# A change to a kernel

A Trainium2 kernel in raw Bass for eight cores. Each change is traced through the code before it is run; then its result is given, and at the end why.

## The inputs

From the reference program:

~~~python
kernel_name = 'mk_recurrent_d1_jaxref_1024_81da50'
def setup_inputs(seed: int = 0):
    np.random.seed(seed)
    _w = jnp.asarray
    def _L0_attn_setup():
        import jax, jax.numpy as jnp
        import numpy as np
        N_HEAD = 16
        LATENT = 32
        def _rotate_half(x):
            xe = x[..., ::2]
            xo = x[..., 1::2]
            return jnp.stack((-xo, xe), axis=-1).reshape(x.shape)
        def _rope_tables(T, latent_dim, dtype):
            inv_freq = 1.0 / 10000.0 ** (jnp.arange(0, latent_dim, 2, dtype=jnp.float32) / latent_dim)
            t = jnp.arange(T, dtype=jnp.float32)
            freqs = jnp.outer(t, inv_freq)
            cos = jnp.repeat(jnp.cos(freqs), 2, axis=-1)[:, :latent_dim]
            sin = jnp.repeat(jnp.sin(freqs), 2, axis=-1)[:, :latent_dim]
            return (cos.astype(dtype), sin.astype(dtype))
        key = jax.random.key(seed)
        ks = jax.random.split(key, 14)
        C = 1024
        hd = C // N_HEAD
        L = LATENT
        s = 0.02
        return {'x': jax.random.normal(ks[0], (4, 2048, C), jnp.float32), 'c_attn_w': jax.random.normal(ks[1], (3 * C, C), jnp.float32) * s, 'c_attn_b': jnp.zeros((3 * C,), jnp.float32), 'q2l_w': jax.random.normal(ks[2], (L, hd), jnp.float32) * s, 'q2l_b': jnp.zeros((L,), jnp.float32), 'kv2l_w': jax.random.normal(ks[3], (L, hd), jnp.float32) * s, 'kv2l_b': jnp.zeros((L,), jnp.float32), 'l2o_w': jax.random.normal(ks[4], (hd, L), jnp.float32) * s, 'l2o_b': jnp.zeros((hd,), jnp.float32), 'wqk_w': jax.random.normal(ks[5], (L, L), jnp.float32) * s, 'wqk_b': jnp.zeros((L,), jnp.float32), 'cproj_w': jax.random.normal(ks[6], (C, C), jnp.float32) * s, 'cproj_b': jnp.zeros((C,), jnp.float32)}
    _L0_attn_in = _L0_attn_setup()
    def _L0_ffn_setup():
        import jax, jax.numpy as jnp
        import numpy as np
        DIM = 1024
        HIDDEN = 3072
        SCALE = 1.0 / 127.0
        def _dequant(w_int, dtype):
            return w_int.astype(dtype) * jnp.asarray(SCALE, dtype)
        key = jax.random.key(seed)
        k_x, k_g, k_u, k_d = jax.random.split(key, 4)
        x = jax.random.normal(k_x, (4, 2048, DIM), dtype=jnp.float32)
        w_gate = jax.random.randint(k_g, (HIDDEN, DIM), -127, 128, dtype=jnp.int32)
        w_up = jax.random.randint(k_u, (HIDDEN, DIM), -127, 128, dtype=jnp.int32)
        w_down = jax.random.randint(k_d, (DIM, HIDDEN), -127, 128, dtype=jnp.int32)
        return {'x': x, 'w_gate': w_gate, 'w_up': w_up, 'w_down': w_down}
    _L0_ffn_in = _L0_ffn_setup()
    _d = {
        "L0_attn_x": _L0_attn_in["x"],
        "L0_attn_c_attn_w": _L0_attn_in["c_attn_w"],
        "L0_attn_c_attn_b": _L0_attn_in["c_attn_b"],
        "L0_attn_q2l_w": _L0_attn_in["q2l_w"],
        "L0_attn_q2l_b": _L0_attn_in["q2l_b"],
        "L0_attn_kv2l_w": _L0_attn_in["kv2l_w"],
        "L0_attn_kv2l_b": _L0_attn_in["kv2l_b"],
        "L0_attn_l2o_w": _L0_attn_in["l2o_w"],
        "L0_attn_l2o_b": _L0_attn_in["l2o_b"],
        "L0_attn_wqk_w": _L0_attn_in["wqk_w"],
        "L0_attn_wqk_b": _L0_attn_in["wqk_b"],
        "L0_attn_cproj_w": _L0_attn_in["cproj_w"],
        "L0_attn_cproj_b": _L0_attn_in["cproj_b"],
        "L0_ffn_w_gate": _L0_ffn_in["w_gate"],
        "L0_ffn_w_up": _L0_ffn_in["w_up"],
        "L0_ffn_w_down": _L0_ffn_in["w_down"],
    }
    _x0 = _d["L0_attn_x"]
    _d["L0_attn_x"] = jax.random.normal(jax.random.fold_in(jax.random.key(seed), 1), (8, 2048, 1024), dtype=_x0.dtype)
    del _x0
    return _d
~~~

## The kernel

This version passes the check below. Parts that the changes do not touch are left out, as marked.

~~~python
import math
import numpy as np
import ml_dtypes
import concourse.bass as bass
import concourse.mybir as mybir
from concourse.bass_utils import run_bass_kernel_spmd
from contextlib import ExitStack
F32 = mybir.dt.float32
BF16 = mybir.dt.bfloat16
I32 = mybir.dt.int32
AF = mybir.ActivationFunctionType
ALU = mybir.AluOpType
AX = mybir.AxisListType
T = 2048
C = 1024
H = 16
HD = 64
L = 32
FF = 3072
NT = T // 128
NCT = C // 128
NHT = FF // 128
S127 = 1.0 / 127.0
SCL = 1.0 / math.sqrt(L)
EPS = 1e-5
NCORES = 8
NEG = -1.0e30
def _rope_tables():
    inv = 1.0 / (10000.0 ** (np.arange(0, L, 2, dtype=np.float64) / L))
    t = np.arange(T, dtype=np.float64)
    fr = np.outer(t, inv)
    cos = np.repeat(np.cos(fr), 2, axis=-1)[:, :L]
    sin = np.repeat(np.sin(fr), 2, axis=-1)[:, :L]
    sins = sin.copy()
    sins[:, 1::2] = -sin[:, 1::2]
    return cos.T.astype(np.float32), sins.T.astype(np.float32)
CB = {}
# ... lines 38 to 42 left out
NCB = _o
CF = {"qb": (0, 1), "kb": (1, 2), "wqkb": (2, 3), "l2ob": (3, 4), "bcp": (4, 12), "eps": (12, 13)}
NCF = 13
CE = {"bq_lo": (0, 128), "bq_hi": (128, 256), "bkv_lo": (256, 384), "bkv_hi": (384, 512),
      "bqkv": (512, 536)}
NCE = 536
def _host_prep(inp):
# ... lines 50 to 60 left out
    def pair(wt):
        m = np.zeros((128, 64), dtype=f)
        m[0:64, 0:32] = wt
        m[64:128, 32:64] = wt
        return m
    bdq = pair(inp["L0_attn_q2l_w"].T)
    bdkv = pair(inp["L0_attn_kv2l_w"].T)
# ... lines 68 to 73 left out
    wqk1 = np.zeros((128, 128), dtype=f)
    wqk2 = np.zeros((128, 128), dtype=f)
    perm = np.zeros((128, 128), dtype=f)
# ... lines 77 to 95 left out
    cf[:, 0] = np.tile(inp["L0_attn_q2l_b"], 4)
    cf[:, 1] = np.tile(inp["L0_attn_kv2l_b"], 4)
    cf[:, 2] = np.tile(inp["L0_attn_wqk_b"], 4)
    cf[:, 3] = np.tile(inp["L0_attn_l2o_b"], 2)
# ... lines 100 to 110 left out
    d["cos"] = np.ascontiguousarray(np.tile(cosT, (4, 1)))
    d["sins"] = np.ascontiguousarray(np.tile(sinsT, (4, 1)))
    return d
_SHARED_SPECS = [
# ... lines 115 to 117 left out
    ("cb", [128, NCB], F32), ("cf", [128, NCF], F32), ("ce", [128, NCE], F32),
    ("cos", [128, T], F32), ("sins", [128, T], F32),
]
UNITS = [(0, 0), (1, 0), (0, 1), (1, 1), (2, 0), (2, 1), (0, 2), (1, 2), (2, 2),
         (3, 0), (3, 1), (3, 2), (0, 3), (1, 3), (2, 3), (3, 3)]
PE0 = ["F0", 0, "F1", 1, 2, 3, "F2", 4, 5, 6, 7, 8, "F3", 9, 10, 11, 12, 13, "V", 14, 15]
ACT0 = ("n0 f0 f1 n1 f2 n2 f3 n3 n4 f4 f5 n5 f6 n6 f7 r0 n7 n8 r1 n9 r2 f8 f9 n10 f10 f11 r3 "
        "n11 n12 r4 r5 n13 r6 n14 r7 f12 f13 f14 f15 n15 r8 r9 r10 r11 r12 f16 f17 f18 f19 f20 "
        "f21 f22 f23 r13 r14").split()
DVE0 = ("s0 s1 s2 s3 s4 s5 d0 s6 d1 s7 s8 d2 s9 d3 s10 d4 s11 d5 s12 d6 s13 d7 s14 d8 s15 "
        "d9 d10 d11 d12 d13 d14 d15").split()
FOLDS = [(kd, 2 * g + a) for g in range(4) for kd in range(2) for a in range(2)
         ] + [(2, p) for p in range(8)]
M_UNITS = [(t, g, c) for t in range(NT) for g in range(4) for c in range(t // 4 + 1)]
X_STEPS = [(g, j, i) for g in range(4) for j in range(4) for i in range(4 * j + 4)]
def x_span(j, i):
    qoff = max(512 * j, 128 * i)
    return qoff, 512 * j + 512 - qoff
def m_width(t, c):
    return 512 if c < t // 4 else 128 * (t % 4 + 1)
def _plan():
    items = []
    size = {"V": 8, "G": 8, "U": 8, "NT": 4, "D": 24, "CF": 2, "BO": 16, "CP": 4}
    plan = []
    first = [("V", tt) for tt in range(NT)]
    for ht in range(NHT):
        for ch in range(4):
            first += [("G", ht, ch), ("U", ht, ch)]
    late = []
# ... lines 147 to 151 left out
    for ch in range(4):
        late += [("CP", d, ch) for d in range(NCT)]
    at = [0]
    def emit(queue, n):
        while n > 0 and queue:
            if at[0] == 0:
                items.append(queue[0])
            m = size[queue[0][0]]
            k = min(n, m - at[0])
            plan.append(("f", len(items) - 1, at[0], at[0] + k))
            n -= k
            at[0] += k
            if at[0] == m:
                queue.pop(0)
                at[0] = 0
    def whole(queue):
        if at[0]:
            emit(queue, size[queue[0][0]] - at[0])
    emit(first, 16)
    plan.append(("R",))
    weight = [4 * m_width(t, c) / 0.96 + 300 for (t, g, c) in M_UNITS]
    per = sum(size[q[0]] for q in first) / sum(weight)
    owed = 0.0
# ... lines 175 to 185 left out
    mm = sum(size[q[0]] if q[0] != "BO" else 4 for q in late if q[0] != "CP" or q[2] < 2)
# ... lines 187 to 206 left out
    return items, plan
ITEMS, PLAN = _plan()
ITEM_NO = {it: k for k, it in enumerate(ITEMS)}
LAST_MM = {"V": 8, "G": 8, "U": 8, "NT": 4, "D": 24, "CF": 2, "BO": 16, "CP": 4}
WEIGHTS = []
for _it in ITEMS:
    if _it[0] in ("G", "U") and _it[2] == 0:
        WEIGHTS.append((_it[0], _it[1]))
    if _it[0] == "D" and _it[2] == 0:
        WEIGHTS += [("D", _it[1], c) for c in range(3)]
    if _it[0] == "CF" and _it[2] == 0:
        WEIGHTS += [("CF", _it[1], a) for a in range(2)]
W_NO = {w: n for n, w in enumerate(WEIGHTS)}
NSLOT = 6
W_DONE = [ITEM_NO[("BO", w[1])] if w[0] == "CF" else ITEM_NO[(w[0], w[1], 3)] for w in WEIGHTS]
def build_nc():
    nc = bass.Bass("TRN2", target_bir_lowering=False)
    dram = {}
    dram["x"] = nc.dram_tensor("x", [T, C], F32, kind="ExternalInput").ap()
    dram["xT"] = nc.dram_tensor("xT", [C, T], F32, kind="ExternalInput").ap()
    for nm, shp, dt in _SHARED_SPECS:
        dram[nm] = nc.dram_tensor(nm, shp, dt, kind="ExternalInput").ap()
    out_h = nc.dram_tensor("out", [C, T], F32, kind="ExternalOutput").ap()
    es = ExitStack()
    with es:
        def alloc(name, shape, dt):
            return es.enter_context(nc.sbuf_tensor(name, shape, dt))
        def sem(name):
            return es.enter_context(nc.semaphore(name))
        cb = alloc("cb_s", [128, NCB], BF16)
        cf = alloc("cf_s", [128, NCF], F32)
        bqk = alloc("bqk", [128, 12], F32)
# ... lines 239 to 244 left out
        qT = alloc("qT", [128, 4 * T], BF16)
        kT = alloc("kT", [128, 4 * T], BF16)
# ... lines 247 to 253 left out
        PS = es.enter_context(nc.psum_tensor("PS", [128, 4096], F32))
        def cst(nm):
            return cb[:, CB[nm][0]:CB[nm][1]]
        def cfc(nm):
            return cf[:, CF[nm][0]:CF[nm][1]]
        def bank(b):
            return PS[:, b * 512:(b + 1) * 512]
# ... lines 261 to 263 left out
        sg = [pT1[:, 0:512], pT1[:, 512:1024]]
        uu = [pT1[:, 1024:1536], pT1[:, 1536:2048]]
        gS = xnT
        off = [0]
        def early(cols, dt):
            o = off[0]
            off[0] += cols * (2 if dt == F32 else 1)
            assert off[0] <= NHT * T, off[0]
            a = hbuf[:, o:off[0]]
            return a.bitcast(F32) if dt == F32 else a
        xst = [early(1024, F32) for _ in range(3)]
        xn = [early(1024, BF16) for _ in range(3)]
        raw = [early(1024, BF16) for _ in range(12)]
        wp = [early(4096, BF16) for _ in range(3)]
        cos_f = early(2048, F32)
        sins_f = early(2048, F32)
# ... lines 280 to 282 left out
        def cec(nm):
            return ce[:, CE[nm][0]:CE[nm][1]]
        hb_f = hbuf[:].bitcast(F32)
        def xt_piece(d, ch):
            return hb_f[:, d * 2048 + ch * 512: d * 2048 + (ch + 1) * 512]
        tmp_f = [hb_f[:, 16384 + b * 512: 16384 + (b + 1) * 512] for b in range(4)]
        def wc(g, d):
            o = g * 1024 + d * 128
            return kT[:, o:o + 128]
        cb_in = sem("cb_in")
        cf_in = sem("cf_in")
        tab_in = sem("tab_in")
        x_in = [sem("x_in%d" % b) for b in range(3)]
        xnT_in = [sem("xnT_in%d" % b) for b in range(3)]
        raw_in = [sem("raw_in%d" % b) for b in range(12)]
        w_in = [sem("w_in%d" % b) for b in range(NSLOT)]
        xt_in = [sem("xt_in%d" % b) for b in range(NCT)]
        out_st = sem("out_st")
# ... lines 301 to 303 left out
        nrm_s = sem("nrm_s")
        bias_mm = sem("bias_mm")
        bias_v = sem("bias_v")
        fold_mm = sem("fold_mm")
        fold_ev = sem("fold_ev")
        qk_mm = sem("qk_mm")
        qk_v = sem("qk_v")
        rope_mm = sem("rope_mm")
        rope_ev = sem("rope_ev")
        full = [sem("full0"), sem("full1")]
        done = [sem("done0"), sem("done1")]
        prod_v = sem("prod_v")
# ... lines 316 to 328 left out
        for (g, j, i) in X_STEPS:
            diag_count.append((diag_count[-1] if diag_count else 0) + (1 if i >= 4 * j else 0))
        def xn_count(tiles, b):
            return 16 * len([t for t in range(tiles) if t % 3 == b])
        def sync_prog(sy):
            sy.dma_start(out=cf[:], in_=dram["cf"]).then_inc(cf_in, 16)
            sy.dma_start(out=ce, in_=dram["ce"]).then_inc(cf_in, 16)
            def transpose(tt):
                sy.wait_ge(nrm_s, tt + 1)
                sy.dma_start_transpose(
                    out=xnT[:].rearrange("p (c t) -> p c t", c=NCT)[:, :, tt * 128:(tt + 1) * 128],
                    in_=xn[tt % 3]).then_inc(xnT_in[tt % 3], 16)
            for tt in range(NT):
                if tt >= 3:
                    transpose(tt - 3)
                sy.dma_start(out=xst[tt % 3], in_=dram["x"][tt * 128:(tt + 1) * 128, :]
                             ).then_inc(x_in[tt % 3], 16)
                if tt == 2:
                    sy.dma_start(out=cos_f, in_=dram["cos"]).then_inc(tab_in, 16)
                    sy.dma_start(out=sins_f, in_=dram["sins"]).then_inc(tab_in, 16)
            for tt in range(NT - 3, NT):
                transpose(tt)
            k = ITEM_NO[("D", 7, 3)]
            sy.wait_ge(full[k % 2], k // 2 + 1)
            sy.wait_ge(full[(k - 1) % 2], (k - 1) // 2 + 1)
            for d in range(NCT):
                sy.dma_start(out=hb_f[:, d * 2048:(d + 1) * 2048],
                             in_=dram["xT"][d * 128:(d + 1) * 128, :]).then_inc(xt_in[d], 16)
            for n in range(32):
                ch, d = n // 8, n % 8
                sy.wait_ge(add_v, n + 1)
                sy.dma_start(out=out_h[d * 128:(d + 1) * 128, ch * 512:(ch + 1) * 512],
                             in_=xt_piece(d, ch)).then_inc(out_st, 16)
            sy.wait_ge(out_st, 32 * 16)
        def gpsimd_prog(po):
            po.dma_start(out=cb[:], in_=dram["cb"]).then_inc(cb_in, 16)
            for n, (kd, p) in enumerate(FOLDS):
                if n >= 12:
                    po.wait_ge(fold_mm, n - 11)
                po.dma_start(out=raw[n % 12], in_=dram["wqkv"][kd * 8 + p]
                             ).then_inc(raw_in[n % 12], 16)
            def weight(n):
                w = WEIGHTS[n]
                if w[0] == "G":
                    src = dram["wg"][w[1]]
                elif w[0] == "U":
                    src = dram["wu"][w[1]]
                elif w[0] == "D":
                    src = dram["wd"][w[1]][:, w[2] * 1024:(w[2] + 1) * 1024]
                else:
                    src = dram["wcp"][2 * w[1] + w[2]]
                po.dma_start(out=slot[n % NSLOT], in_=src).then_inc(w_in[n % NSLOT], 16)
            for n in range(NSLOT):
                weight(n)
            nxt = NSLOT
            for e in PLAN:
                if e[0] == "f" and e[3] == LAST_MM[ITEMS[e[1]][0]]:
                    k = e[1]
                    while nxt < len(WEIGHTS) and W_DONE[nxt - NSLOT] == k:
                        po.wait_ge(full[k % 2], k // 2 + 1)
                        weight(nxt)
                        nxt += 1
                if e[0] == "X":
                    n = e[1]
                    g, j, i = X_STEPS[n]
                    if i >= 4 * j:
                        p3 = pT[n % 2][:].rearrange("p (h q) -> p h q", h=4)[:, :, 0:128]
                        po.wait_ge(x_ev, n + 1)
                        po.affine_select(out=p3, in_=p3, pattern=[[0, 4], [1, 128]],
                                         compare_op=ALU.is_ge, fill=0.0, base=0,
                                         channel_multiplier=-1).then_inc(mask_p, 1)
        def tensor_prog(pe):
            def mm(out, lhsT, rhs, start=True, stop=True):
                return pe.matmul(out, lhsT, rhs, start=start, stop=stop,
                                 skip_group_check=True)
            pe.wait_ge(cf_in, 32)
            bq = cec("bqkv")
            for kd in range(3):
                lo = cec("bq_lo" if kd == 0 else "bkv_lo")
                hi = cec("bq_hi" if kd == 0 else "bkv_hi")
                ev = bq[:, kd * 8:(kd + 1) * 8:2]
                od = bq[:, kd * 8 + 1:(kd + 1) * 8:2]
                mm(bank(4)[:, kd * 4:kd * 4 + 4], lo, ev, True, False)
                ins = mm(bank(4)[:, kd * 4:kd * 4 + 4], hi, od, False, True)
            ins.then_inc(bias_mm, 1)
            pe.wait_ge(cb_in, 16)
            def fold(n):
                kd, p = FOLDS[n]
                b = bank(6 + n % 2)
                pe.wait_ge(raw_in[n % 12], 16 * (n // 12 + 1))
                if n >= 2:
                    pe.wait_ge(fold_ev, n - 1)
                for ct in range(NCT):
                    ins = mm(b[:, ct * 64:(ct + 1) * 64], raw[n % 12][:, ct * 128:(ct + 1) * 128],
                             cst("bdq") if kd == 0 else cst("bdkv"))
                ins.then_inc(fold_mm, 1)
            def qk(u):
                g, ch = UNITS[u]
                pe.wait_ge(fold_ev, 4 * (g + 1))
                for b in range(3):
                    pe.wait_ge(xnT_in[b], xn_count(4 * ch + 4, b))
                if u >= 2:
                    pe.wait_ge(qk_v, 4 * (u - 1))
                for kd in range(2):
                    for ct in range(NCT):
                        ins = mm(bank(2 * (u % 2) + kd),
                                 wp[kd][:, ct * 512 + g * 128: ct * 512 + (g + 1) * 128],
                                 xnT[:, ct * T + ch * 512: ct * T + (ch + 1) * 512],
                                 ct == 0, ct == NCT - 1)
                    ins.then_inc(qk_mm, 1)
            def rope(u):
                qc, qs, kc, ks = rot[u % 2]
                pe.wait_ge(qk_v, 4 * u + 2)
                if u == 0:
                    pe.wait_ge(bias_v, 2)
                if u >= 1:
                    pe.wait_ge(rope_ev, 2 * u - 1)
                mm(bank(4), cst("wqk1"), qc, True, False)
                mm(bank(4), cst("wqk2"), qs, False, True).then_inc(rope_mm, 1)
                pe.wait_ge(qk_v, 4 * u + 4)
                if u >= 1:
                    pe.wait_ge(rope_ev, 2 * u)
                mm(bank(5), cst("ident"), kc, True, False)
                mm(bank(5), cst("perm"), ks, False, True).then_inc(rope_mm, 1)
            for s in PE0:
                if s == "V":
                    for n in range(16, 24):
                        fold(n)
                elif isinstance(s, str):
                    g = int(s[1])
                    for n in range(4 * g, 4 * g + 4):
                        fold(n)
                else:
                    qk(s)
                    if s >= 1:
                        rope(s - 1)
            def item(k, a, b):
                it = ITEMS[k]
                kind = it[0]
                ps = bank(k % 2)
                if a == 0:
                    if k >= 2:
                        pe.wait_ge(done[k % 2], k // 2)
                    else:
                        pe.wait_ge(qk_v, 60)
                if kind == "V":
                    tt = it[1]
                    if a == 0:
                        pe.wait_ge(fold_ev, 24)
                    for ct in range(a, b):
                        ins = mm(ps, xnT[:, ct * T + tt * 128: ct * T + (tt + 1) * 128],
                                 wp[2][:, ct * 512:(ct + 1) * 512], ct == 0, ct == NCT - 1)
                elif kind in ("G", "U"):
                    ht, ch = it[1], it[2]
                    w = W_NO[(kind, ht)]
                    if a == 0 and ch == 0:
                        pe.wait_ge(w_in[w % NSLOT], 16 * (w // NSLOT + 1))
                    for ct in range(a, b):
                        ins = mm(ps, slot[w % NSLOT][:, ct * 128:(ct + 1) * 128],
                                 xnT[:, ct * T + ch * 512: ct * T + (ch + 1) * 512],
                                 ct == 0, ct == NCT - 1)
# ... lines 490 to 495 left out
                elif kind == "D":
                    d, ch = it[1], it[2]
                    for ht in range(a, b):
                        w = W_NO[("D", d, ht // 8)]
                        if ch == 0 and ht % 8 == 0:
                            pe.wait_ge(w_in[w % NSLOT], 16 * (w // NSLOT + 1))
                        if d == 0:
                            pe.wait_ge(prod_v, 4 * ht + ch + 1)
                        ins = mm(ps, slot[w % NSLOT][:, (ht % 8) * 128:(ht % 8 + 1) * 128],
                                 hbuf[:, ht * T + ch * 512: ht * T + (ch + 1) * 512],
                                 ht == 0, ht == NHT - 1)
# ... lines 507 to 536 left out
            def maxima(n):
                t, g, c = M_UNITS[n]
                N = m_width(t, c)
                diag = c == t // 4
                if n == 0:
                    pe.wait_ge(qk_v, 64)
                    pe.wait_ge(rope_ev, 32)
                    pe.wait_ge(fold_ev, 24)
                else:
                    pe.wait_ge(m_v, 2 * n - 1)
                bk = [bank(2 + 2 * ((2 * n + h // 2) % 3) + h % 2) for h in range(4)]
                for h in range(4):
                    hs = slice(32 * h, 32 * h + 32)
                    ins = mm(bk[h][:, 0:N], qT[hs, g * T + t * 128: g * T + (t + 1) * 128],
                             kT[hs, g * T + c * 512: g * T + c * 512 + N], True, not diag)
                    if not diag and h % 2 == 1:
                        ins.then_inc(m_mm, 1)
                if diag:
                    for h in range(4):
                        ins = mm(bk[h][:, N - 128:N], cst("ident"), cst("mneg"), False, True)
                        if h % 2 == 1:
                            ins.then_inc(m_mm, 1)
            def scores(n):
                g, j, i = X_STEPS[n]
                qoff, N = x_span(j, i)
                if n == 0:
                    pe.wait_ge(m_v, 320)
                else:
                    pe.wait_ge(x_ev, n)
                if g == 0 and i == 0:
                    k = ITEM_NO[("NT", j)]
                    pe.wait_ge(done[k % 2], k // 2 + 1)
                for h in range(4):
                    hs = slice(32 * h, 32 * h + 32)
                    mm(bank(4 + h)[:, 0:N], kT[hs, g * T + i * 128: g * T + (i + 1) * 128],
                       qT[hs, g * T + qoff: g * T + qoff + N], True, False)
                for h in range(4):
                    h4 = slice(32 * h, 32 * h + 4)
                    ins = mm(bank(4 + h)[:, 0:N], cst("sel")[h4, g * 128:(g + 1) * 128],
                             negm[h4, qoff:qoff + N], False, True)
                ins.then_inc(x_mm, 1)
            def av(n):
                g, j, i = X_STEPS[n]
                qoff, N = x_span(j, i)
                o = qoff - 512 * j
                idx = 4 * g + j
                if n == 0:
                    pe.wait_ge(m_v, 320)
                    for k in (ITEM_NO[("V", 14)], ITEM_NO[("V", 15)]):
                        pe.wait_ge(done[k % 2], k // 2 + 1)
                if i == 0 and idx >= 1:
                    pe.wait_ge(y_v, 4 * (idx - 1) + 2)
                pe.wait_ge(x_ev, n + 1)
                if i >= 4 * j:
                    pe.wait_ge(mask_p, diag_count[n])
                last = i == 4 * j + 3
                for h in range(4):
                    mm(bank(2)[32 * h:32 * h + 32, o:o + N],
                       vS[:, i * 512 + (4 * g + h) * 32: i * 512 + (4 * g + h + 1) * 32],
                       pT[n % 2][:, h * 512:h * 512 + N], i == 0, last)
                for h in range(4):
                    ins = mm(bank(3)[32 * h:32 * h + 32, o:o + N], cst("ones"),
                             pT[n % 2][:, h * 512:h * 512 + N], i == 0, last)
                ins.then_inc(av_mm, 1)
            for e in PLAN:
                if e[0] == "f":
                    item(e[1], e[2], e[3])
                elif e[0] == "R":
                    rope(15)
                elif e[0] == "M":
                    maxima(e[1])
                elif e[0] == "X":
                    scores(e[1])
                    if e[1] >= 1:
                        av(e[1] - 1)
                else:
                    av(len(X_STEPS) - 1)
        def vector_prog(ve):
            ve.memset(Mt[:], 0.0).then_inc(set_v, 1)
# ... lines 616 to 622 left out
            def stats(tt):
                s = st[:, tt * 16:(tt + 1) * 16]
                x = xst[tt % 3]
                ve.wait_ge(x_in[tt % 3], 16 * (tt // 3 + 1))
                ve.bn_stats(s[:, 0:6], x[:, 0:512]).then_inc(stat_v, 1)
                ve.bn_stats(s[:, 6:12], x[:, 512:1024]).then_inc(stat_v, 1)
                ve.wait_ge(stat_v, 5 * tt + 2)
                ve.bn_aggr(s[:, 12:14], s[:, 0:12]).then_inc(stat_v, 1)
                ve.wait_ge(root_s, tt + 1)
                ve.reciprocal(s[:, 14:15], s[:, 14:15]).then_inc(stat_v, 1)
                ve.wait_ge(stat_v, 5 * tt + 4)
                ve.tensor_scalar(s[:, 15:16], s[:, 12:13], s[:, 14:15], -1.0, ALU.mult, ALU.mult
                                 ).then_inc(stat_v, 1)
            def tables(u):
                g, ch = UNITS[u]
                qc, qs, kc, ks = rot[u % 2]
                sl = slice(ch * 512, (ch + 1) * 512)
                if u == 0:
                    ve.wait_ge(bias_mm, 1)
                    ve.tensor_scalar(bqk[:, 0:4], bank(4)[:, 0:4], cfc("qb"), None, ALU.add
                                     ).then_inc(bias_v, 1)
                    ve.tensor_scalar(bqk[:, 4:12], bank(4)[:, 4:12], cfc("kb"), None, ALU.add
                                     ).then_inc(bias_v, 1)
                    ve.wait_ge(bias_v, 2)
                    ve.wait_ge(tab_in, 32)
                if u >= 2:
                    ve.wait_ge(rope_mm, 2 * (u - 1))
                ve.wait_ge(qk_mm, 2 * u + 1)
                b = bank(2 * (u % 2))
                ve.scalar_tensor_tensor(qc, b, bqk[:, g:g + 1], cos_f[:, sl], ALU.add, ALU.mult
                                        ).then_inc(qk_v, 1)
                ve.scalar_tensor_tensor(qs, b, bqk[:, g:g + 1], sins_f[:, sl], ALU.add, ALU.mult
                                        ).then_inc(qk_v, 1)
                ve.wait_ge(qk_mm, 2 * u + 2)
                b = bank(2 * (u % 2) + 1)
                ve.scalar_tensor_tensor(kc, b, bqk[:, 4 + g:5 + g], cos_f[:, sl],
                                        ALU.add, ALU.mult).then_inc(qk_v, 1)
                ve.scalar_tensor_tensor(ks, b, bqk[:, 4 + g:5 + g], sins_f[:, sl],
                                        ALU.add, ALU.mult).then_inc(qk_v, 1)
            for s in DVE0:
                if s[0] == "s":
                    stats(int(s[1:]))
                else:
                    tables(int(s[1:]))
            def product(ht, ch):
                k = ITEM_NO[("U", ht, ch)]
                n = 4 * ht + ch
                ve.wait_ge(done[k % 2], k // 2 + 1)
                k = ITEM_NO[("G", ht, ch)]
                ve.wait_ge(done[k % 2], k // 2 + 1)
                ve.tensor_tensor(hbuf[:, ht * T + ch * 512: ht * T + (ch + 1) * 512],
                                 sg[n % 2], uu[n % 2], ALU.mult).then_inc(prod_v, 1)
            Mt4 = Mt[:].rearrange("p (t h r) -> p t h r", t=NT, h=4)
            def mp_buf(t, g):
                b = (4 * t + g) % 2
                return mp[:, b * 16:(b + 1) * 16].rearrange("p (h c) -> p h c", h=4)
            def halves(n):
                t, g, c = M_UNITS[n]
                N = m_width(t, c)
                if c == 0 and 4 * t + g >= 2:
                    ve.wait_ge(mt_v, 4 * t + g - 1)
                for hp in range(2):
                    k = 2 * n + hp
                    pr = PS[:, (2 + 2 * (k % 3)) * 512:(4 + 2 * (k % 3)) * 512].rearrange(
                        "p (h q) -> p h q", h=2)
                    ve.wait_ge(m_mm, k + 1)
                    ve.tensor_reduce(mp_buf(t, g)[:, 2 * hp:2 * hp + 2, c], pr[:, :, 0:N],
                                     AX.X, ALU.max).then_inc(m_v, 1)
            def row_max(n):
                t, g, c = M_UNITS[n]
                ve.wait_ge(m_v, 2 * n + 2)
                ve.tensor_reduce(Mt4[:, t, :, g], mp_buf(t, g)[:, :, 0:c + 1], AX.X, ALU.max
                                 ).then_inc(mt_v, 1)
# ... lines 696 to 710 left out
            def gate_out(d, ch):
                n = 4 * d + ch
                k = ITEM_NO[("D", d, ch)]
                s = gS[:, d * T + ch * 512: d * T + (ch + 1) * 512]
                ve.wait_ge(th_s, n + 1)
                ve.scalar_tensor_tensor(s, s, 1.0, bank(k % 2), ALU.add, ALU.mult
                                        ).then_inc(done[k % 2], 1)
            def bias_out():
                for g in range(4):
                    k = ITEM_NO[("BO", g)]
                    ve.wait_ge(done[k % 2], k // 2 + 1)
                ve.tensor_reduce(bout[:], bo_sb[:].rearrange("p (g d k) -> p d g k", g=4, d=8),
                                 AX.XY, ALU.add).then_inc(bo_v, 1)
                ve.wait_ge(bo_v, 1)
                ve.scalar_tensor_tensor(bout[:], cfc("bcp"), 0.5 * S127, bout[:],
                                        ALU.mult, ALU.add).then_inc(bo_v, 1)
# ... lines 727 to 745 left out
            held = []
            to_max = []
            for e in PLAN:
                if e[0] == "M":
                    halves(e[1])
                    for n in to_max:
                        row_max(n)
# ... lines 753 to 779 left out
        def scalar_prog(sc):
            def normalise(tt):
                s = st[:, tt * 16:(tt + 1) * 16]
                sc.wait_ge(stat_v, 5 * tt + 3)
                sc.activation(s[:, 14:15], s[:, 13:14], AF.Sqrt, bias=cfc("eps")
                              ).then_inc(root_s, 1)
                sc.wait_ge(stat_v, 5 * tt + 5)
                if tt >= 3:
                    sc.wait_ge(xnT_in[tt % 3], 16 * (tt // 3))
                sc.activation(xn[tt % 3], xst[tt % 3], AF.Identity, bias=s[:, 15:16],
                              scale=s[:, 14:15]).then_inc(nrm_s, 1)
            def fold_read(n):
                kd, p = FOLDS[n]
                sc.wait_ge(fold_mm, n + 1)
                sc.activation(wp[kd].rearrange("p (c m) -> p c m", c=NCT)[:, :, p * 64:(p + 1) * 64],
                              bank(6 + n % 2).rearrange("p (c m) -> p c m", c=NCT),
                              AF.Identity).then_inc(fold_ev, 1)
            def rope_read(u):
                g, ch = UNITS[u]
                sl = slice(g * T + ch * 512, g * T + (ch + 1) * 512)
                sc.wait_ge(rope_mm, 2 * u + 1)
                sc.activation(qT[:, sl], bank(4), AF.Identity, bias=cfc("wqkb")
                              ).then_inc(rope_ev, 1)
                sc.wait_ge(rope_mm, 2 * u + 2)
                sc.activation(kT[:, sl], bank(5), AF.Identity).then_inc(rope_ev, 1)
            sc.wait_ge(cf_in, 32)
            for s in ACT0:
                if s[0] == "n":
                    normalise(int(s[1:]))
                elif s[0] == "f":
                    fold_read(int(s[1:]))
                else:
                    rope_read(int(s[1:]))
            for e in PLAN:
                if e[0] == "R":
                    rope_read(15)
                elif e[0] == "X":
                    n = e[1]
                    g, j, i = X_STEPS[n]
                    N = x_span(j, i)[1]
# ... lines 820 to 830 left out
                elif e[0] == "f" and e[3] == LAST_MM[ITEMS[e[1]][0]]:
# ... lines 832 to 835 left out
                    if kind == "CP":
                        continue
                    sc.wait_ge(full[k % 2], k // 2 + 1)
                    if kind == "V":
                        sc.activation(vS[:, it[1] * 512:(it[1] + 1) * 512], ps, AF.Identity
                                      ).then_inc(done[k % 2], 1)
                    elif kind in ("G", "U"):
                        n = 4 * it[1] + it[2]
                        if n >= 2:
                            sc.wait_ge(prod_v, n - 1)
                        if kind == "G":
                            sc.activation(sg[n % 2], ps, AF.Silu, scale=S127
# ... lines 848 to 888 left out
~~~

## The check

Each version is built for the chip and then run in the instruction-level simulator with its race detector on. The run must end, and the outputs must be finite and agree with the reference within bounds. A version can fail by a data race, a semaphore race, a deadlock, NaN or inf, wrong values, a read of memory that it has not written, or a refusal by the build. The simulator fills memory that was never written with NaN and refuses most reads of bytes that still belong to an earlier tile.

## Change 1, to the kernel above

~~~diff
--- before.py
+++ after.py
@@ -118,14 +118,14 @@
     ("cb", [128, NCB], F32), ("cf", [128, NCF], F32), ("ce", [128, NCE], F32),
     ("cos", [128, T], F32), ("sins", [128, T], F32),
 ]
-UNITS = [(0, 0), (1, 0), (0, 1), (1, 1), (2, 0), (2, 1), (0, 2), (1, 2), (2, 2),
-         (3, 0), (3, 1), (3, 2), (0, 3), (1, 3), (2, 3), (3, 3)]
-PE0 = ["F0", 0, "F1", 1, 2, 3, "F2", 4, 5, 6, 7, 8, "F3", 9, 10, 11, 12, 13, "V", 14, 15]
-ACT0 = ("n0 f0 f1 n1 f2 n2 f3 n3 n4 f4 f5 n5 f6 n6 f7 r0 n7 n8 r1 n9 r2 f8 f9 n10 f10 f11 r3 "
-        "n11 n12 r4 r5 n13 r6 n14 r7 f12 f13 f14 f15 n15 r8 r9 r10 r11 r12 f16 f17 f18 f19 f20 "
-        "f21 f22 f23 r13 r14").split()
-DVE0 = ("s0 s1 s2 s3 s4 s5 d0 s6 d1 s7 s8 d2 s9 d3 s10 d4 s11 d5 s12 d6 s13 d7 s14 d8 s15 "
-        "d9 d10 d11 d12 d13 d14 d15").split()
+UNITS = [(0, 0), (0, 1), (1, 0), (1, 1), (0, 2), (1, 2), (2, 0), (2, 1), (2, 2),
+         (0, 3), (1, 3), (2, 3), (3, 0), (3, 1), (3, 2), (3, 3)]
+EARLY_HT = 3
+FIRST = [("ff", 0), ("w", 0), ("q", 0),
+         ("ff", 1), ("q", 1), ("w", 1), ("q", 2), ("q", 3),
+         ("ff", 2), ("q", 4), ("q", 5), ("w", 2), ("q", 6), ("q", 7), ("q", 8),
+         ("ff", 3), ("q", 9), ("q", 10), ("q", 11), ("w", 3), ("q", 12), ("q", 13), ("q", 14),
+         ("w", 4), ("w", 5), ("q", 15)]
 FOLDS = [(kd, 2 * g + a) for g in range(4) for kd in range(2) for a in range(2)
          ] + [(2, p) for p in range(8)]
 M_UNITS = [(t, g, c) for t in range(NT) for g in range(4) for c in range(t // 4 + 1)]
@@ -137,10 +137,10 @@
     return 512 if c < t // 4 else 128 * (t % 4 + 1)
 def _plan():
     items = []
-    size = {"V": 8, "G": 8, "U": 8, "NT": 4, "D": 24, "CF": 2, "BO": 16, "CP": 4}
+    size = {"W": 8, "V": 8, "G": 8, "U": 8, "NT": 4, "D": 24, "CF": 2, "BO": 16, "CP": 4}
     plan = []
     first = [("V", tt) for tt in range(NT)]
-    for ht in range(NHT):
+    for ht in range(EARLY_HT, NHT):
         for ch in range(4):
             first += [("G", ht, ch), ("U", ht, ch)]
     late = []
@@ -167,8 +167,34 @@
     def whole(queue):
         if at[0]:
             emit(queue, size[queue[0][0]] - at[0])
+    tiles = list(range(NT))
+    clock = 0
+    def normalise(upto):
+        while tiles and tiles[0] < upto:
+            plan.append(("S", tiles.pop(0)))
+    normalise(6)
+    for what, a in FIRST:
+        if what == "ff":
+            normalise(4 * a + 4)
+            for ht in range(EARLY_HT):
+                for kind in "GU":
+                    emit([(kind, ht, a)], 8)
+                    clock += 8
+                    normalise(6 + clock // 16)
+        elif what == "w":
+            for n in range(4 * a, 4 * a + 4):
+                emit([("W", n)], 8)
+                clock += 2
+        else:
+            normalise(4 * UNITS[a][1] + 4)
+            plan.append(("Q", a))
+            clock += 16
+            normalise(6 + clock // 16)
+            if a >= 1:
+                plan.append(("R", a - 1))
+                clock += 4
     emit(first, 16)
-    plan.append(("R",))
+    plan.append(("R", 15))
     weight = [4 * m_width(t, c) / 0.96 + 300 for (t, g, c) in M_UNITS]
     per = sum(size[q[0]] for q in first) / sum(weight)
     owed = 0.0
@@ -207,7 +233,7 @@
     return items, plan
 ITEMS, PLAN = _plan()
 ITEM_NO = {it: k for k, it in enumerate(ITEMS)}
-LAST_MM = {"V": 8, "G": 8, "U": 8, "NT": 4, "D": 24, "CF": 2, "BO": 16, "CP": 4}
+LAST_MM = {"W": 8, "V": 8, "G": 8, "U": 8, "NT": 4, "D": 24, "CF": 2, "BO": 16, "CP": 4}
 WEIGHTS = []
 for _it in ITEMS:
     if _it[0] in ("G", "U") and _it[2] == 0:
@@ -218,6 +244,7 @@
         WEIGHTS += [("CF", _it[1], a) for a in range(2)]
 W_NO = {w: n for n, w in enumerate(WEIGHTS)}
 NSLOT = 6
+NRAW = 6
 W_DONE = [ITEM_NO[("BO", w[1])] if w[0] == "CF" else ITEM_NO[(w[0], w[1], 3)] for w in WEIGHTS]
 def build_nc():
     nc = bass.Bass("TRN2", target_bir_lowering=False)
@@ -264,7 +291,7 @@
         sg = [pT1[:, 0:512], pT1[:, 512:1024]]
         uu = [pT1[:, 1024:1536], pT1[:, 1536:2048]]
         gS = xnT
-        off = [0]
+        off = [EARLY_HT * T]
         def early(cols, dt):
             o = off[0]
             off[0] += cols * (2 if dt == F32 else 1)
@@ -273,7 +300,7 @@
             return a.bitcast(F32) if dt == F32 else a
         xst = [early(1024, F32) for _ in range(3)]
         xn = [early(1024, BF16) for _ in range(3)]
-        raw = [early(1024, BF16) for _ in range(12)]
+        raw = [early(1024, BF16) for _ in range(NRAW)]
         wp = [early(4096, BF16) for _ in range(3)]
         cos_f = early(2048, F32)
         sins_f = early(2048, F32)
@@ -294,7 +321,7 @@
         tab_in = sem("tab_in")
         x_in = [sem("x_in%d" % b) for b in range(3)]
         xnT_in = [sem("xnT_in%d" % b) for b in range(3)]
-        raw_in = [sem("raw_in%d" % b) for b in range(12)]
+        raw_in = [sem("raw_in%d" % b) for b in range(NRAW)]
         w_in = [sem("w_in%d" % b) for b in range(NSLOT)]
         xt_in = [sem("xt_in%d" % b) for b in range(NCT)]
         out_st = sem("out_st")
@@ -304,8 +331,6 @@
         nrm_s = sem("nrm_s")
         bias_mm = sem("bias_mm")
         bias_v = sem("bias_v")
-        fold_mm = sem("fold_mm")
-        fold_ev = sem("fold_ev")
         qk_mm = sem("qk_mm")
         qk_v = sem("qk_v")
         rope_mm = sem("rope_mm")
@@ -330,6 +355,8 @@
             diag_count.append((diag_count[-1] if diag_count else 0) + (1 if i >= 4 * j else 0))
         def xn_count(tiles, b):
             return 16 * len([t for t in range(tiles) if t % 3 == b])
+        def last_fold(g):
+            return ITEM_NO[("W", 4 * g + 3)]
         def sync_prog(sy):
             sy.dma_start(out=cf[:], in_=dram["cf"]).then_inc(cf_in, 16)
             sy.dma_start(out=ce, in_=dram["ce"]).then_inc(cf_in, 16)
@@ -362,11 +389,10 @@
             sy.wait_ge(out_st, 32 * 16)
         def gpsimd_prog(po):
             po.dma_start(out=cb[:], in_=dram["cb"]).then_inc(cb_in, 16)
-            for n, (kd, p) in enumerate(FOLDS):
-                if n >= 12:
-                    po.wait_ge(fold_mm, n - 11)
-                po.dma_start(out=raw[n % 12], in_=dram["wqkv"][kd * 8 + p]
-                             ).then_inc(raw_in[n % 12], 16)
+            def raw_tile(n):
+                kd, p = FOLDS[n]
+                po.dma_start(out=raw[n % NRAW], in_=dram["wqkv"][kd * 8 + p]
+                             ).then_inc(raw_in[n % NRAW], 16)
             def weight(n):
                 w = WEIGHTS[n]
                 if w[0] == "G":
@@ -380,8 +406,17 @@
                 po.dma_start(out=slot[n % NSLOT], in_=src).then_inc(w_in[n % NSLOT], 16)
             for n in range(NSLOT):
                 weight(n)
+                if n % 2 == 1:
+                    po.wait_ge(x_in[n % 3], 16)
+            for n in range(NRAW):
+                po.wait_ge(nrm_s, n + 1)
+                raw_tile(n)
             nxt = NSLOT
             for e in PLAN:
+                if e[0] == "f" and ITEMS[e[1]][0] == "W" and ITEMS[e[1]][1] + NRAW < 24:
+                    k = e[1]
+                    po.wait_ge(full[k % 2], k // 2 + 1)
+                    raw_tile(ITEMS[k][1] + NRAW)
                 if e[0] == "f" and e[3] == LAST_MM[ITEMS[e[1]][0]]:
                     k = e[1]
                     while nxt < len(WEIGHTS) and W_DONE[nxt - NSLOT] == k:
@@ -408,30 +443,21 @@
                 hi = cec("bq_hi" if kd == 0 else "bkv_hi")
                 ev = bq[:, kd * 8:(kd + 1) * 8:2]
                 od = bq[:, kd * 8 + 1:(kd + 1) * 8:2]
-                mm(bank(4)[:, kd * 4:kd * 4 + 4], lo, ev, True, False)
-                ins = mm(bank(4)[:, kd * 4:kd * 4 + 4], hi, od, False, True)
+                mm(bank(6)[:, kd * 4:kd * 4 + 4], lo, ev, True, False)
+                ins = mm(bank(6)[:, kd * 4:kd * 4 + 4], hi, od, False, True)
             ins.then_inc(bias_mm, 1)
             pe.wait_ge(cb_in, 16)
-            def fold(n):
-                kd, p = FOLDS[n]
-                b = bank(6 + n % 2)
-                pe.wait_ge(raw_in[n % 12], 16 * (n // 12 + 1))
-                if n >= 2:
-                    pe.wait_ge(fold_ev, n - 1)
-                for ct in range(NCT):
-                    ins = mm(b[:, ct * 64:(ct + 1) * 64], raw[n % 12][:, ct * 128:(ct + 1) * 128],
-                             cst("bdq") if kd == 0 else cst("bdkv"))
-                ins.then_inc(fold_mm, 1)
             def qk(u):
                 g, ch = UNITS[u]
-                pe.wait_ge(fold_ev, 4 * (g + 1))
+                for k in (last_fold(g) - 1, last_fold(g)):
+                    pe.wait_ge(done[k % 2], k // 2 + 1)
                 for b in range(3):
                     pe.wait_ge(xnT_in[b], xn_count(4 * ch + 4, b))
                 if u >= 2:
                     pe.wait_ge(qk_v, 4 * (u - 1))
                 for kd in range(2):
                     for ct in range(NCT):
-                        ins = mm(bank(2 * (u % 2) + kd),
+                        ins = mm(bank(2 + 2 * (u % 2) + kd),
                                  wp[kd][:, ct * 512 + g * 128: ct * 512 + (g + 1) * 128],
                                  xnT[:, ct * T + ch * 512: ct * T + (ch + 1) * 512],
                                  ct == 0, ct == NCT - 1)
@@ -443,25 +469,13 @@
                     pe.wait_ge(bias_v, 2)
                 if u >= 1:
                     pe.wait_ge(rope_ev, 2 * u - 1)
-                mm(bank(4), cst("wqk1"), qc, True, False)
-                mm(bank(4), cst("wqk2"), qs, False, True).then_inc(rope_mm, 1)
+                mm(bank(6), cst("wqk1"), qc, True, False)
+                mm(bank(6), cst("wqk2"), qs, False, True).then_inc(rope_mm, 1)
                 pe.wait_ge(qk_v, 4 * u + 4)
                 if u >= 1:
                     pe.wait_ge(rope_ev, 2 * u)
-                mm(bank(5), cst("ident"), kc, True, False)
-                mm(bank(5), cst("perm"), ks, False, True).then_inc(rope_mm, 1)
-            for s in PE0:
-                if s == "V":
-                    for n in range(16, 24):
-                        fold(n)
-                elif isinstance(s, str):
-                    g = int(s[1])
-                    for n in range(4 * g, 4 * g + 4):
-                        fold(n)
-                else:
-                    qk(s)
-                    if s >= 1:
-                        rope(s - 1)
+                mm(bank(7), cst("ident"), kc, True, False)
+                mm(bank(7), cst("perm"), ks, False, True).then_inc(rope_mm, 1)
             def item(k, a, b):
                 it = ITEMS[k]
                 kind = it[0]
@@ -469,12 +483,18 @@
                 if a == 0:
                     if k >= 2:
                         pe.wait_ge(done[k % 2], k // 2)
-                    else:
-                        pe.wait_ge(qk_v, 60)
-                if kind == "V":
+                if kind == "W":
+                    n = it[1]
+                    pe.wait_ge(raw_in[n % NRAW], 16 * (n // NRAW + 1))
+                    for ct in range(NCT):
+                        ins = mm(ps[:, ct * 64:(ct + 1) * 64],
+                                 raw[n % NRAW][:, ct * 128:(ct + 1) * 128],
+                                 cst("bdq") if FOLDS[n][0] == 0 else cst("bdkv"))
+                elif kind == "V":
                     tt = it[1]
-                    if a == 0:
-                        pe.wait_ge(fold_ev, 24)
+                    if a == 0 and tt == 0:
+                        for kf in (last_fold(5) - 1, last_fold(5)):
+                            pe.wait_ge(done[kf % 2], kf // 2 + 1)
                     for ct in range(a, b):
                         ins = mm(ps, xnT[:, ct * T + tt * 128: ct * T + (tt + 1) * 128],
                                  wp[2][:, ct * 512:(ct + 1) * 512], ct == 0, ct == NCT - 1)
@@ -483,6 +503,9 @@
                     w = W_NO[(kind, ht)]
                     if a == 0 and ch == 0:
                         pe.wait_ge(w_in[w % NSLOT], 16 * (w // NSLOT + 1))
+                    if a == 0 and w == 0:
+                        for t3 in range(3):
+                            pe.wait_ge(xnT_in[t3], xn_count(4 * ch + 4, t3))
                     for ct in range(a, b):
                         ins = mm(ps, slot[w % NSLOT][:, ct * 128:(ct + 1) * 128],
                                  xnT[:, ct * T + ch * 512: ct * T + (ch + 1) * 512],
@@ -541,7 +564,6 @@
                 if n == 0:
                     pe.wait_ge(qk_v, 64)
                     pe.wait_ge(rope_ev, 32)
-                    pe.wait_ge(fold_ev, 24)
                 else:
                     pe.wait_ge(m_v, 2 * n - 1)
                 bk = [bank(2 + 2 * ((2 * n + h // 2) % 3) + h % 2) for h in range(4)]
@@ -601,15 +623,17 @@
             for e in PLAN:
                 if e[0] == "f":
                     item(e[1], e[2], e[3])
+                elif e[0] == "Q":
+                    qk(e[1])
                 elif e[0] == "R":
-                    rope(15)
+                    rope(e[1])
                 elif e[0] == "M":
                     maxima(e[1])
                 elif e[0] == "X":
                     scores(e[1])
                     if e[1] >= 1:
                         av(e[1] - 1)
-                else:
+                elif e[0] == "E":
                     av(len(X_STEPS) - 1)
         def vector_prog(ve):
             ve.memset(Mt[:], 0.0).then_inc(set_v, 1)
@@ -639,31 +663,26 @@
                 sl = slice(ch * 512, (ch + 1) * 512)
                 if u == 0:
                     ve.wait_ge(bias_mm, 1)
-                    ve.tensor_scalar(bqk[:, 0:4], bank(4)[:, 0:4], cfc("qb"), None, ALU.add
+                    ve.tensor_scalar(bqk[:, 0:4], bank(6)[:, 0:4], cfc("qb"), None, ALU.add
                                      ).then_inc(bias_v, 1)
-                    ve.tensor_scalar(bqk[:, 4:12], bank(4)[:, 4:12], cfc("kb"), None, ALU.add
+                    ve.tensor_scalar(bqk[:, 4:12], bank(6)[:, 4:12], cfc("kb"), None, ALU.add
                                      ).then_inc(bias_v, 1)
                     ve.wait_ge(bias_v, 2)
                     ve.wait_ge(tab_in, 32)
                 if u >= 2:
                     ve.wait_ge(rope_mm, 2 * (u - 1))
                 ve.wait_ge(qk_mm, 2 * u + 1)
-                b = bank(2 * (u % 2))
+                b = bank(2 + 2 * (u % 2))
                 ve.scalar_tensor_tensor(qc, b, bqk[:, g:g + 1], cos_f[:, sl], ALU.add, ALU.mult
                                         ).then_inc(qk_v, 1)
                 ve.scalar_tensor_tensor(qs, b, bqk[:, g:g + 1], sins_f[:, sl], ALU.add, ALU.mult
                                         ).then_inc(qk_v, 1)
                 ve.wait_ge(qk_mm, 2 * u + 2)
-                b = bank(2 * (u % 2) + 1)
+                b = bank(3 + 2 * (u % 2))
                 ve.scalar_tensor_tensor(kc, b, bqk[:, 4 + g:5 + g], cos_f[:, sl],
                                         ALU.add, ALU.mult).then_inc(qk_v, 1)
                 ve.scalar_tensor_tensor(ks, b, bqk[:, 4 + g:5 + g], sins_f[:, sl],
                                         ALU.add, ALU.mult).then_inc(qk_v, 1)
-            for s in DVE0:
-                if s[0] == "s":
-                    stats(int(s[1:]))
-                else:
-                    tables(int(s[1:]))
             def product(ht, ch):
                 k = ITEM_NO[("U", ht, ch)]
                 n = 4 * ht + ch
@@ -746,7 +765,11 @@
             held = []
             to_max = []
             for e in PLAN:
-                if e[0] == "M":
+                if e[0] == "S":
+                    stats(e[1])
+                elif e[0] == "R":
+                    tables(e[1])
+                elif e[0] == "M":
                     halves(e[1])
                     for n in to_max:
                         row_max(n)
@@ -790,29 +813,24 @@
                               scale=s[:, 14:15]).then_inc(nrm_s, 1)
             def fold_read(n):
                 kd, p = FOLDS[n]
-                sc.wait_ge(fold_mm, n + 1)
+                k = ITEM_NO[("W", n)]
                 sc.activation(wp[kd].rearrange("p (c m) -> p c m", c=NCT)[:, :, p * 64:(p + 1) * 64],
-                              bank(6 + n % 2).rearrange("p (c m) -> p c m", c=NCT),
-                              AF.Identity).then_inc(fold_ev, 1)
+                              bank(k % 2).rearrange("p (c m) -> p c m", c=NCT),
+                              AF.Identity).then_inc(done[k % 2], 1)
             def rope_read(u):
                 g, ch = UNITS[u]
                 sl = slice(g * T + ch * 512, g * T + (ch + 1) * 512)
                 sc.wait_ge(rope_mm, 2 * u + 1)
-                sc.activation(qT[:, sl], bank(4), AF.Identity, bias=cfc("wqkb")
+                sc.activation(qT[:, sl], bank(6), AF.Identity, bias=cfc("wqkb")
                               ).then_inc(rope_ev, 1)
                 sc.wait_ge(rope_mm, 2 * u + 2)
-                sc.activation(kT[:, sl], bank(5), AF.Identity).then_inc(rope_ev, 1)
+                sc.activation(kT[:, sl], bank(7), AF.Identity).then_inc(rope_ev, 1)
             sc.wait_ge(cf_in, 32)
-            for s in ACT0:
-                if s[0] == "n":
-                    normalise(int(s[1:]))
-                elif s[0] == "f":
-                    fold_read(int(s[1:]))
-                else:
-                    rope_read(int(s[1:]))
             for e in PLAN:
-                if e[0] == "R":
-                    rope_read(15)
+                if e[0] == "S":
+                    normalise(e[1])
+                elif e[0] == "R":
+                    rope_read(e[1])
                 elif e[0] == "X":
                     n = e[1]
                     g, j, i = X_STEPS[n]
@@ -836,7 +854,9 @@
                     if kind == "CP":
                         continue
                     sc.wait_ge(full[k % 2], k // 2 + 1)
-                    if kind == "V":
+                    if kind == "W":
+                        fold_read(it[1])
+                    elif kind == "V":
                         sc.activation(vS[:, it[1] * 512:(it[1] + 1) * 512], ps, AF.Identity
                                       ).then_inc(done[k % 2], 1)
                     elif kind in ("G", "U"):
~~~

### Trace

1. The hunks in the diff's order.
- `UNITS`: new order. `PE0`, `ACT0` and `DVE0` go; `EARLY_HT = 3` and `FIRST` come.
- `_plan`: kind `W` of size 8; `first` starts at ht 3; a prologue emits S, G/U, W, Q and R events.
- `LAST_MM` gains `W`; `NRAW = 6`.
- `off` starts at `EARLY_HT * T`; `raw` and `raw_in` shrink from 12 to 6.
- `fold_mm` and `fold_ev` go; `last_fold` comes.
- GpSimd: waits on `x_in` and `nrm_s`, then a raw tile after each of the first 18 W items.
- TensorE: bias in bank 6, qk in banks 2-5, rope in 6-7, folds as items in banks 0-1; new `xnT_in` waits in G/U; PLAN dispatch for Q, R and E.
- VectorE and ScalarE: the same banks; stats, tables, normalise and rope_read are driven from PLAN.

2. Plan order. `normalise(6)` gives S0..S5. `("ff", 0)` then runs `for ht in range(EARLY_HT)` and `for kind in "GU"`, so the items are 0 G(0,0), 1 U(0,0), 2 G(1,0), 3 U(1,0), 4 G(2,0), 5 U(2,0). W0..W3 are items 6..9. The second `ff` gives G(0,1), U(0,1), G(1,1) and so on. The first three ht now run chunk by chunk, where the old loop ran all four chunks of one ht before the next. From ht 3 on the order is again by ht.

3. Space. Known early columns before: xst 6144, xn 3072, raw 12288, wp 12288, tables 8192, total 41984. After: offset 6144 + 6144 + 3072 + 6144 + 12288 + 8192 = 41984. The six raw tiles dropped equal 3 * 2048 columns exactly, so the printed part of the sum against `NHT * T` = 49152 does not move. Column 6144 also keeps the F32 bitcast aligned.

4. Weights. `WEIGHTS` takes items with ch 0: G0, U0, G1, U1, G2, U2 fill slots 0..5. Weight 6 (G3) reuses slot 0 after `W_DONE[0]` = G(0,3), which lies in the fourth `ff`. G(0,3), U(0,3), G(1,3) and the rest follow in rising item order, so the `while nxt` test meets each in turn. The slot rotation holds.

5. GpSimd start. `po.wait_ge(x_in[n % 3], 16)` is met at n = 1, 3, 5 on x_in[1], x_in[0], x_in[2], all raised by the first three x loads. Could tile 3's load meet the x_in[0] wait in place of tile 0's? Sync issues it only after `transpose(0)` has waited `nrm_s` 1, which follows tile 0's full landing. The six `nrm_s` waits need S0..S5, which stand first in PLAN.

6. Raw reuse. W0 releases raw[0] through `full[k % 2]`, raised by TensorE's last matmul of the item; the increment sits in the left-out lines of `item`. W6 then waits `raw_in[0]` at 32. The order is complete, given that increment.

7. PSUM. Items use banks 0-1, qk uses 2-5, rope uses 6-7. Is the bias result in bank 6 overwritten before VectorE reads it? `rope(0)` waits `bias_v` 2, so no. Does `maxima` on banks 2-7 overtake readers? It waits `qk_v` 64 and `rope_ev` 32, covering all six banks. Dropping `qk_v, 60` for items 0 and 1 is covered, since nothing earlier uses banks 0-1.

8. Fold results. `qk(u)` waits on both parities of `done` for W items 4g+2 and 4g+3. ScalarE raises `done` in FIFO order, and the counts include W 4g and 4g+1. `last_fold(5)` is W23, and the V item waits for it.

9. Transposed x. G and U read xnT. `if a == 0 and w == 0` holds for G(0,ch) at every ch: for ch 0 it waits 32, 16, 16; the later items of that `ff` follow on TensorE's queue. For ch 3 the counts are 96, 80, 80. Reads are covered.

10. What G/U handling on ScalarE waits for. The printed lines are `n = 4 * it[1] + it[2]`, `if n >= 2:` and `sc.wait_ge(prod_v, n - 1)`. The diff's last hunk stops at `elif kind in ("G", "U"):`, so they are unchanged. Does n still equal the number of products before this one? In the old order it did: G(1,0) had n = 4, four products stood earlier, and three were asked for.

11. By hand in the new order:
- Item 0, G(0,0): n = 0, no wait; sg[0] is written.
- Item 1, U(0,0): n = 0, no wait.
- VectorE can run `product(0, 0)`, leaving `prod_v` at 1 at most.
- Item 2, G(1,0): n = 4, so ScalarE waits for `prod_v` 3.

Which products could supply the other two? `product(1, 0)` waits for `done` of U(1,0) and G(1,0), items 3 and 2. Both are raised by ScalarE behind the stopped wait. `product(2, 0)` needs items 5 and 4, likewise behind it. Every other product belongs to still later items.

12. Could something else raise `prod_v`? The printed increment is the one in `product`, one per call. TensorE's `pe.wait_ge(prod_v, 4 * ht + ch + 1)` in the D branch relies on exactly one per (ht, ch). VectorE's dispatch of U items lies in partly left-out lines, but no placement there yields an early third product, because `product` itself waits for `done` of its own G and U.

13. What the stop reaches. The Trainium skill's PSUM page states that the ScalarE queue is strict FIFO, so nothing after item 2 passes the wait. `done[0]` stays at 1 (item 0) and `done[1]` at 1 (item 1). TensorE computes items 2 and 3, then item 4 waits `done[0]` 2 and stops. No W item runs, so qk(0), tables(0) and GpSimd's raw reloads never happen. ScalarE waits on VectorE's product, and the product waits on ScalarE: a closed cycle independent of timing.

14. Remaining places, briefly. `sg[n % 2]` with n = 0, 4, 8 would always choose sg[0], and the D wait on `prod_v` no longer identifies its own product; both lie beyond the stop. The aliasing of the hbuf columns past 6144 also comes later. Before the stop only G(0,0), U(0,0), the first normalise steps, the transposes and the weight loads run; steps 5, 7 and 9 find their accesses ordered.

15. Weighing. The `prod_v` count still follows ht-major numbering while the first three ht are issued chunk-major. The wait for 3 with at most 1 reachable is met at the third item on every schedule. The forecast is a hang, with ScalarE stopped at G(1,0).

Verdict before the run: it deadlocks (chance of passing: 2 in 100).

### Result

The version deadlocked.

~~~text
DeadlockException: Deadlock detected!
simulate(): machine quiescent with 5 timeline(s) still parked — deadlock:
  Core 0: DVE waits for ACT, ACT waits for DVE.
  Core 0: DVE is stuck at I-8183 (EventSemaphore, just before kernel.py:656): root_s (Sem132) is 7 and must be >= 8. ACT I-9970 (Activation, kernel.py:807) would add 1, but comes 6 instructions after I-9964, where ACT is stuck; 8 more instructions would add to it.
  Core 0: ACT is stuck at I-9964 (EventSemaphore, just before kernel.py:867): prod_v (Sem144) is 1 and must be >= 3. DVE I-8189 (TensorTensor, kernel.py:692) would add 1, but comes 6 instructions after I-8183, where DVE is stuck; 94 more instructions would add to it.
  Core 0: PE is stuck at I-224 (EventSemaphore, just before kernel.py:437): done0 (Sem142) is 1 and must be >= 2. ACT I-9965 (Activation, kernel.py:867) would add 1, but comes 1 instruction after I-9964, where ACT is stuck; 154 more instructions would add to it.
  Core 0: SP is stuck at I-74 (EventSemaphore, just before kernel.py:365): nrm_s (Sem133) is 7 and must be >= 8. ACT I-9973 (Activation, kernel.py:812) would add 1, but comes 9 instructions after I-9964, where ACT is stuck; 8 more instructions would add to it.
  Core 0: PL is stuck at I-11328 (EventSemaphore, just before kernel.py:394): full0 (Sem140) is 2 and must be >= 4. PE I-233 (Matmult, kernel.py:437) would add 1, but comes 9 instructions after I-224, where PE is stuck; 153 more instructions would add to it.
~~~

## Trying a fix

Step 11 found this fault. ACT is stuck at I-9964 with prod_v at 1, needing 3: item 2, G(1,0), got n = 4 from the ht-major formula. The chunk-major prologue permits only one earlier product. Numbering products by U-item order repairs ScalarE, product and the D wait.

~~~diff
--- before.py
+++ after.py
@@ -234,4 +234,5 @@
 ITEMS, PLAN = _plan()
 ITEM_NO = {it: k for k, it in enumerate(ITEMS)}
+PROD_NO = {it[1:]: n for n, it in enumerate([u for u in ITEMS if u[0] == "U"])}
 LAST_MM = {"W": 8, "V": 8, "G": 8, "U": 8, "NT": 4, "D": 24, "CF": 2, "BO": 16, "CP": 4}
 WEIGHTS = []
@@ -524,5 +525,5 @@
                             pe.wait_ge(w_in[w % NSLOT], 16 * (w // NSLOT + 1))
                         if d == 0:
-                            pe.wait_ge(prod_v, 4 * ht + ch + 1)
+                            pe.wait_ge(prod_v, PROD_NO[(ht, ch)] + 1)
                         ins = mm(ps, slot[w % NSLOT][:, (ht % 8) * 128:(ht % 8 + 1) * 128],
                                  hbuf[:, ht * T + ch * 512: ht * T + (ch + 1) * 512],
@@ -686,5 +687,5 @@
             def product(ht, ch):
                 k = ITEM_NO[("U", ht, ch)]
-                n = 4 * ht + ch
+                n = PROD_NO[(ht, ch)]
                 ve.wait_ge(done[k % 2], k // 2 + 1)
                 k = ITEM_NO[("G", ht, ch)]
@@ -861,5 +862,5 @@
                                       ).then_inc(done[k % 2], 1)
                     elif kind in ("G", "U"):
-                        n = 4 * it[1] + it[2]
+                        n = PROD_NO[(it[1], it[2])]
                         if n >= 2:
                             sc.wait_ge(prod_v, n - 1)
~~~

G(1,0) becomes product 1 and waits for nothing; G(2,0) waits for prod_v 1, already reached. Successive products alternate the two sg and uu buffers, and each D wait counts its own product. From ht 3 the numbers equal the old ones. The remaining risk is left-out code: rot or another early buffer may alias pT1, now used in the prologue, and VectorE must issue products in U-item order. Passing is more likely than not. Chance of passing: 77 in 100.

The patched version passed the check.

The pass confirms that ScalarE's waits, the `sg`/`uu` slots and the D wait work with products numbered in U-item order. It fits both guesses at left-out lines, that no alias of `pT1` does harm and that VectorE issues products in U-item order; the patched version was not run on a chip. The patch cures the fault, adds no wait and gives up neither the chunk-major prologue nor its overlap. The slot and D-wait hunks were not tested alone. The printed lines show no further place to mend.

## Why change 1 failed

The deciding rule, that a wait which no reachable increment meets never ends, comes from the code and the message. Before the change the loop `for ht in range(NHT)`, then ch, made 4·ht + ch the true ordinal of a product, so the same formula could serve as count and slot index. A chip would hang too: the Trainium skill's hang page lists unsatisfiable waits.

The trace in hindsight. The trace's forecast was right, and steps 10 and 11 decided it.

Step 14 is false in "Before the stop only G(0,0), U(0,0), the first normalise steps, the transposes and the weight loads run": `full0` is 2, so G(1,0)'s matmuls ran; `prod_v` is 1, so `product(0, 0)` ran; Pool stands at the W0 wait, past issuing its six raw loads.

Step 13's cycle holds as a dependency, but VectorE parked earlier, in `stats(7)` on `root_s`, whose next increment is also behind ScalarE's stop.

Step 14's second fault, the D wait and slot choice, is absent from the patched version, which uses `PROD_NO` in both. Steps 6 and 12 leaned on left-out lines; the counts printed agree with both.

To carry over. When a change reorders work items, check every semaphore target and rotating buffer index that takes a formula of item coordinates, such as `4 * ht + ch`, for an ordinal, and renumber those that no longer match the new issue order, starting with the first item whose coordinates jump. An address that only names where an item's data lies, such as `ht * T + ch * 512` in `hbuf`, needs no renumbering.
